# A change to a kernel

A Trainium2 kernel in Tile for eight cores. Each change is traced through the code before it is run; then its result is given, and at the end why.

## The inputs

From the reference program:

~~~python
kernel_name = 'mk_seq_postln_d1_jaxref_r8_30e129'
~~~

The reference program's inputs, by name, type and shape, before any split over the cores:

~~~text
L0_attn_x: bfloat16 [16, 512, 128]
L0_attn_w_qkv: bfloat16 [128, 384]
L0_attn_b_qkv: bfloat16 [384]
L0_attn_w_proj: bfloat16 [128, 128]
L0_attn_b_proj: bfloat16 [128]
L0_ffn_attn_nw: bfloat16 [128]
L0_ffn_attn_nb: bfloat16 [128]
L0_ffn_wg: bfloat16 [128, 8]
L0_ffn_inter_w: bfloat16 [8, 128, 512]
L0_ffn_inter_b: bfloat16 [8, 512]
L0_ffn_output_w: bfloat16 [8, 512, 128]
L0_ffn_output_b: bfloat16 [8, 128]
L0_ffn_res_inter_w: bfloat16 [128, 512]
L0_ffn_res_inter_b: bfloat16 [512]
L0_ffn_res_output_w: bfloat16 [512, 128]
L0_ffn_res_output_b: bfloat16 [128]
L0_ffn_res_coef: bfloat16 [128, 2]
~~~

## The kernel

This version passes the check below.

~~~python
import math
from contextlib import ExitStack, nullcontext
import concourse.tile as tile
from concourse import bass, mybir
from concourse.libnrt import (
    PhysicalAddress,
    get_dma_mask_from_physical,
    logical_to_physical_core_id,
)
F32 = mybir.dt.float32
BF = mybir.dt.bfloat16
F16 = mybir.dt.float16
I32 = mybir.dt.int32
ALU = mybir.AluOpType
AF = mybir.ActivationFunctionType
AX = mybir.AxisListType
NE = 8
NB = 15
ND = NB - NE
SL = NB * 64
CAP = 1024
ISQ = 128.0 ** -0.5
GROUP = [list(range(8))]
def input_shard_spec():
    cores = ("core_a", "core_b", "hbm")
    return {"L0_attn_x": (cores, None, None), "L0_ffn_inter_w": (cores, None, None),
            "L0_ffn_inter_b": (cores, None), "L0_ffn_output_w": (cores, None, None)}
def kernel(tc, ins, outs):
    nc = tc.nc
    V, S, G, PE, SP = nc.vector, nc.scalar, nc.gpsimd, nc.tensor, nc.sync
    out = outs[0]
    x = ins["L0_attn_x"]
    pid = nc.vector.partition_id()
    with ExitStack() as es:
        cp = es.enter_context(tc.tile_pool(name="const", bufs=1))
        wp = es.enter_context(tc.tile_pool(name="work", bufs=2))
        pp = es.enter_context(tc.psum_pool(name="ps", bufs=4))
        def ct(shape, dt, name):
            return cp.tile(shape, dt, name=name)
        def wt(shape, dt, name, bufs=None):
            return wp.tile(shape, dt, name=name)
        def ps(b, shape=(128, 512), dt=F32):
            return pp.tile(list(shape), dt, name=f"ps{b}", bufs=2 if b == "x" else 3)
        cnt_mine = ct([16, NE], F32, "cnt_mine")
        cnt_all = ct([16, 8, NE], F32, "cnt_all")
        recv = ct([128, 8, 2, 512], BF, "recv")
        xb = [ct([128, 4, 128], BF, f"xb{b}") for b in range(2)]
        SP.dma_start(out=xb[0][:], in_=x[0].rearrange("(p j) d -> p j d", j=4))
        wqkv = ct([128, 384], BF, "wqkv")
        S.dma_start(out=wqkv[:], in_=ins["L0_attn_w_qkv"][:, :])
        wpj = ct([128, 128], BF, "wpj")
        S.dma_start(out=wpj[:], in_=ins["L0_attn_w_proj"][:, :])
        bcol = ct([128, 3], BF, "bcol")
        SP.dma_start(out=bcol[:], in_=ins["L0_attn_b_qkv"].rearrange("(c p) -> p c", p=128))
        bprow = ct([1, 128], BF, "bprow")
        S.dma_start(out=bprow[:], in_=ins["L0_attn_b_proj"].rearrange("(o d) -> o d", o=1))
        SP.dma_start(out=xb[1][:], in_=x[1].rearrange("(p j) d -> p j d", j=4))
        ncol = ct([128, 2], BF, "ncol")
        SP.dma_start(out=ncol[:, 0:1], in_=ins["L0_ffn_attn_nw"].rearrange("(p o) -> p o", o=1))
        SP.dma_start(out=ncol[:, 1:2], in_=ins["L0_ffn_attn_nb"].rearrange("(p o) -> p o", o=1))
        w1r = ct([128, 512], BF, "w1r")
        SP.dma_start(out=w1r[:], in_=ins["L0_ffn_inter_w"][0])
        b1 = ct([1, 512], BF, "b1")
        SP.dma_start(out=b1[:], in_=ins["L0_ffn_inter_b"][:, :])
        Wm = ct([128, 1024], BF, "Wm")
        S.dma_start(out=Wm[:, 512:1024].rearrange("p (c m) -> p c m", c=4),
                    in_=ins["L0_ffn_output_w"][0].rearrange("(c p) m -> p c m", p=128))
        W = ct([128, NE, 1024], BF, "W")
        Wf = W[:].rearrange("p e i -> p (e i)")
        wgc = ct([128, 10], BF, "wgc")
        SP.dma_start(out=wgc[:, 0:8], in_=ins["L0_ffn_wg"][:, :])
        SP.dma_start(out=wgc[:, 8:10], in_=ins["L0_ffn_res_coef"][:, :])
        rb1 = ct([1, 512], BF, "rb1")
        SP.dma_start(out=rb1[:], in_=ins["L0_ffn_res_inter_b"].rearrange("(o d) -> o d", o=1))
        rw1r = ct([128, 512], BF, "rw1r")
        SP.dma_start(out=rw1r[:], in_=ins["L0_ffn_res_inter_w"][:, :])
        onesbf = ct([128, 128], BF, "onesbf")
        V.memset(onesbf[:], 1.0)
        identbf = ct([128, 128], BF, "identbf")
        G.affine_select(out=identbf[:], in_=onesbf[:], pattern=[[1, 128]], compare_op=ALU.is_equal,
                        fill=0.0, base=0, channel_multiplier=-1)
        ident32 = ct([128, 128], F32, "ident32")
        V.tensor_copy(ident32[:], identbf[:])
        ident16 = ct([128, 128], F16, "ident16")
        V.tensor_copy(ident16[:], identbf[:])
        ones32 = ct([16, 128], F32, "ones32")
        V.memset(ones32[:], 1.0 / 16.0)
        epsc = ct([128, 3], F32, "epsc")
        V.memset(epsc[:, 0:1], 1e-5)
        V.memset(epsc[:, 1:2], 1e-17)
        V.memset(epsc[:, 2:3], -math.log(2.0))
        avg32 = ct([128, 128], F32, "avg32")
        V.memset(avg32[:], 1.0 / 128.0)
        m64 = ct([128, NE], F32, "m64")
        V.memset(m64[:], -64.0)
        erank = ct([128, NE], F32, "erank")
        G.iota(erank[:], pattern=[[-1, NE]], base=NE, channel_multiplier=0, allow_small_or_imprecise_dtypes=True)
        lstrict = ct([128, 128], BF, "lstrict")
        G.affine_select(out=lstrict[:], in_=onesbf[:], pattern=[[1, 128]], compare_op=ALU.is_gt,
                        fill=0.0, base=0, channel_multiplier=-1)
        lincl = ct([128, 128], BF, "lincl")
        G.affine_select(out=lincl[:], in_=onesbf[:], pattern=[[1, 128]], compare_op=ALU.is_ge,
                        fill=0.0, base=0, channel_multiplier=-1)
        def late_setup():
            with tc.issue_after(state[0]["wgf"].ins):
                G.dma_start(out=rw2[:], in_=ins["L0_ffn_res_output_w"].rearrange("(c p) m -> p c m", p=128))
                G.iota(e64[:], pattern=[[64, NE]], base=0, channel_multiplier=0, allow_small_or_imprecise_dtypes=True)
                G.iota(kend[:], pattern=[[64, ND], [-64, NE]], base=448 - 64, channel_multiplier=0,
                       allow_small_or_imprecise_dtypes=True)
                G.iota(pidx[:], pattern=[[0, 1]], base=0, channel_multiplier=1, allow_small_or_imprecise_dtypes=True)
                G.iota(iota_s[:], pattern=[[1, SL]], base=0, channel_multiplier=0, allow_small_or_imprecise_dtypes=True)
                G.iota(sidx[:], pattern=[[128, 8]], base=0, channel_multiplier=1, allow_small_or_imprecise_dtypes=True)
                G.dma_start(out=rb2[:], in_=ins["L0_ffn_res_output_b"].rearrange("(o d) -> o d", o=1))
                G.dma_start(out=b2[0:8, :], in_=ins["L0_ffn_output_b"][:, :])
                for b in range(2):
                    state[b]["eoT1"] = wt([128, 512], BF, "eoT1")
                    G.memset(state[b]["eoT1"][:, 448:512], 0.0)
                G.memset(mhalf[:], -0.5)
                G.memset(phalf[:], 0.5)
                G.memset(rtab[:, 0:8], 1.0)
                G.memset(rtab[:, 8:16], 0.0)
        rw1 = ct([128, 512], BF, "rw1")
        rw2 = ct([128, 4, 128], BF, "rw2")
        rb2 = ct([1, 128], BF, "rb2")
        rb2b = ct([128, 128], F32, "rb2b")
        b2 = ct([128, 128], BF, "b2")
        V.memset(b2[:], 0.0)
        iota_s = ct([128, SL], F16, "iota_s")
        sidx = ct([128, 8], F32, "sidx")
        kend = ct([128, ND, NE], F32, "kend")
        e64 = ct([128, NE], F32, "e64")
        pidx = ct([128, 1], F32, "pidx")
        mhalf = ct([128, 8], F32, "mhalf")
        phalf = ct([128, 8], F32, "phalf")
        rtab = ct([16, 16], F32, "rtab")
        ncf = ct([128, 2], F32, "ncf")
        nw, nb = ncf[:, 0:1], ncf[:, 1:2]
        dcol = ct([128, 1], F32, "dcol")
        fa = ct([128, 128], BF, "fa")
        avgbf = ct([1, 128], BF, "avgbf")
        V.memset(avgbf[:], 1.0 / 128)
        mv_all = ct([128, 2, 4, 2], F32, "mv_all")
        L_all = ct([128, 2, 4, 10], F32, "L_all")
        m8_all = ct([128, 2, 4], F32, "m8_all")
        wgf = ct([128, 10], F32, "wgf")
        wgn = ct([128, 10], F32, "wgn")
        lb = ct([128, 10], F32, "lb")
        S.preload_act_table_set("natural_log_exp_and_others")
        wT = ct([128, 3, 128], BF, "wT")
        p0 = ps("x", (128, 3, 128), BF)
        for i in range(3):
            PE.transpose(p0[:, i], wqkv[:, i * 128:(i + 1) * 128], identbf[:])
        V.tensor_copy(wT[:], p0[:])
        p1 = ps("x", (128, 512))
        PE.matmul(p1[:, 0:128], lhsT=wT[:, 0], rhs=wT[:, 1], start=True, stop=True)
        PE.matmul(p1[:, 128:256], lhsT=wT[:, 2], rhs=wpj[:], start=True, stop=True)
        mq16 = ct([128, 128], F16, "mq16")
        wvp16 = ct([128, 128], F16, "wvp16")
        cb = ct([128, 1], F32, "cb")
        cvb = ct([128, 128], F32, "cvb")
        V.tensor_copy(mq16[:], p1[:, 0:128])
        S.copy(wvp16[:], p1[:, 128:256])
        p2 = ps("x", (128, 512))
        PE.matmul(p2[:, 256:257], lhsT=wT[:, 1], rhs=bcol[:, 0:1], start=True, stop=True)
        V.tensor_copy(cb[:], p2[:, 256:257])
        PE.matmul(p2[:, 384:512], lhsT=bcol[:, 2:3].to_broadcast([128, 128]), rhs=wpj[:], start=True, stop=False)
        PE.matmul(p2[:, 384:512], lhsT=onesbf[0:1, :], rhs=bprow[:], start=False, stop=True)
        V.tensor_copy(cvb[:], p2[:, 384:512])
        state = [dict(), dict()]
        order = dict(prev=None, cur=None)
        def section(after=None):
            order["prev"] = after or order["cur"]
        def mm(*args, **kw):
            with tc.issue_after(order["prev"].ins) if order["prev"] else nullcontext():
                order["cur"] = PE.matmul(*args, **kw)
            return order["cur"]
        def tr(*args, **kw):
            with tc.issue_after(order["prev"].ins) if order["prev"] else nullcontext():
                order["cur"] = PE.transpose(*args, **kw)
            return order["cur"]
        def scores(b):
            st = state[b]
            xT = wt([128, 512], F16, "xT")
            pt = ps(b, (128, 512), BF)
            for j in range(4):
                PE.transpose(pt[:, j * 128:(j + 1) * 128], xb[b][:, j], identbf[:])
            V.tensor_copy(xT[:], pt[:])
            g16 = wt([128, 512], F16, "g16")
            pg = ps(b)
            PE.matmul(pg[:], lhsT=mq16[:], rhs=xT[:], start=True, stop=True)
            S.activation(g16[:], pg[:], AF.Identity, bias=cb[:])
            v16 = wt([128, 4, 129], F16, "v16")
            V.memset(v16[:, :, 128:129], 1.0)
            nmax = wt([128, 4], BF, "nmax")
            for q in range(4):
                if q == 3 and b == 0:
                    project_v(0, xT, v16, st["pq"][2])
                pq = ps(b)
                with tc.issue_after(state[0]["pq"][2].ins) if b else nullcontext():
                    st.setdefault("pq", []).append(
                        PE.matmul(pq[:], lhsT=g16[:, q * 128:(q + 1) * 128], rhs=xT[:], start=True, stop=True))
                with tc.issue_after(state[0]["last_max"].ins) if b else nullcontext():
                    st["last_max"] = V.tensor_reduce(nmax[:, q:q + 1], pq[:], axis=AX.X, op=ALU.max, negate=True)
            st.update(xT=xT, g16=g16, v16=v16, nmax=nmax)
        def project_v(b, xT, v16, after):
            pv = ps("x", (128, 4, 128))
            with tc.issue_after(after.ins):
                for k in range(4):
                    PE.matmul(pv[:, k], lhsT=xT[:, k * 128:(k + 1) * 128], rhs=wvp16[:], start=True, stop=True)
            S.copy(v16[:, :, 0:128], pv[:])
        def softmax(b):
            st = state[b]
            xT, g16, v16, nmax = st["xT"], st["g16"], st["v16"], st["nmax"]
            pT = wt([128, 4, 512], F16, "pT")
            for k in range(4):
                pk = ps(b)
                h = k - 2
                with tc.issue_after(state[0]["yT_t"][h].ins if b else state[1]["pq"][3].ins) if h + b > 0 and h >= 0 else nullcontext():
                    PE.matmul(pk[:], lhsT=xT[:, k * 128:(k + 1) * 128], rhs=g16[:], start=True, stop=False)
                for q in range(4):
                    st["last_pk"] = PE.matmul(pk[:, q * 128:(q + 1) * 128], lhsT=nmax[:, q:q + 1].to_broadcast([128, 128]),
                                              rhs=identbf[:], start=False, stop=(q == 3))
                with tc.issue_after(state[0]["rr_exp"].ins) if b and h >= 0 else nullcontext():
                    st["last_exp"] = S.activation(pT[:, k], pk[:], AF.Exp, scale=ISQ)
            st["pT"] = pT
        def values(b):
            st = state[b]
            pT, v16, xcv = st["pT"], st["v16"], st["xcv_t"]
            y = wt([128, 4, 128], F32, "y")
            rs = wt([128, 4], F32, "rs")
            bst = wt([128, 4, 6], F32, "bst")
            mv = mv_all[:, b]
            for h in range(2):
                pa = ps(b, (128, 2, 256))
                for i in range(2):
                    j = 2 * h + i
                    for k in range(4):
                        with tc.issue_after(state[0]["yT_t"][1].ins) if b else nullcontext():
                            PE.matmul(pa[:, i, 0:129], lhsT=pT[:, k, j * 128:(j + 1) * 128], rhs=v16[:, k],
                                      start=(k == 0), stop=(k == 3))
                V.reciprocal(rs[:, 2 * h:2 * h + 2], pa[:, :, 128])
                for i in range(2):
                    j = 2 * h + i
                    V.scalar_tensor_tensor(y[:, j], pa[:, i, 0:128], rs[:, j:j + 1], xcv[:, j],
                                           op0=ALU.mult, op1=ALU.add)
                    V.bn_stats(bst[:, j], y[:, j])
                    st["last_aggr"] = V.bn_aggr(mv[:, j], bst[:, j])
            st.update(y=y, mv=mv)
        def logits(b):
            st = state[b]
            y, mv = st["y"], st["mv"]
            lv = wt([128, 4], F32, "lv")
            rr = wt([128, 4], F32, "rr")
            if b == 0:
                S.activation(lv[:], mv[:, :, 1], AF.Ln, bias=epsc[:, 1:2])
                st["rr_exp"] = S.activation(rr[:], lv[:], AF.Exp, scale=-0.5)
            else:
                G.tensor_scalar(lv[:], mv[:, :, 1], 1e-17, None, op0=ALU.add)
                G.tensor_tensor(rr[:], lv[:], mhalf[:, 0:4], op=ALU.pow)
            yT = wt([128, 512], F32, "yT")
            st["yT_t"], st["yT_copy"] = [], []
            for h in range(2):
                py = ps(b, (128, 2, 128))
                for i in range(2):
                    t = PE.transpose(py[:, i], y[:, 2 * h + i], ident32[:])
                st["yT_t"].append(t)
                st["yT_copy"].append(S.copy(yT[:, h * 256:(h + 1) * 256], py[:].rearrange("p j t -> p (j t)")))
            pl = ps(b, (128, 4, 10))
            for j in range(4):
                with tc.issue_after(order["cur"].ins) if b else nullcontext():
                    PE.matmul(pl[:, j], lhsT=yT[:, j * 128:(j + 1) * 128], rhs=wgn[:], start=True, stop=True)
            st.update(rr=rr, pl=pl)
        def standardize(b):
            st = state[b]
            mv, y, rr = st["mv"], st["y"], st["rr"]
            nm1 = wt([128, 4], F32, "nm1")
            G.tensor_tensor(nm1[:], mv[:, :, 0], rr[:], op=ALU.mult)
            G.tensor_scalar(nm1[:], nm1[:], -1.0, 1.0, op0=ALU.mult, op1=ALU.add)
            z16 = wt([128, 4, 128], BF, "z16")
            for j in (0, 1) if b == 0 else ():
                with tc.issue_after(state[1]["last_exp"].ins):
                    S.activation(z16[:, j], y[:, j], AF.Identity, bias=nm1[:, j:j + 1], scale=rr[:, j:j + 1])
            for j in (2, 3) if b == 0 else range(4):
                st["z16_last"] = G.tensor_scalar(z16[:, j], y[:, j], rr[:, j:j + 1], nm1[:, j:j + 1], op0=ALU.mult, op1=ALU.add)
            st["z16"] = z16
        def transpose_z(b):
            st = state[b]
            pz = ps(b, (128, 512), BF)
            for j in range(4):
                PE.transpose(pz[:, j * 128:(j + 1) * 128], st["z16"][:, j], identbf[:])
            aT16 = wt([128, 512], BF, "aT16")
            S.copy(aT16[:], pz[:])
            st["aT16"] = aT16
        def fold_n():
            G.tensor_copy(ncf[:], ncol[:])
            G.tensor_tensor(dcol[:], nb, nw, op=ALU.subtract)
            G.tensor_scalar(dcol[:], dcol[:], 1.0 / 128, None, op0=ALU.mult)
            fa_ = G.tensor_scalar(fa[:], identbf[:], nw, dcol[:], op0=ALU.mult, op1=ALU.add)
            with tc.issue_after(fa_.ins):
                for b in range(2):
                    state[b]["xcv_t"] = wt([128, 4, 128], F32, "xcv")
                    state[b]["xcv"] = G.tensor_tensor(state[b]["xcv_t"][:], xb[b][:],
                                                      cvb[:].unsqueeze(1).to_broadcast([128, 4, 128]), op=ALU.add)
            with tc.issue_after(state[1]["xcv"].ins):
                state[0]["wgf"] = G.tensor_scalar(wgf[:], wgc[:], nw, None, op0=ALU.mult)
        def fold_g():
            pw = ps("x", (128, 2, 10))
            with tc.issue_after(state[0]["last_pk"].ins):
                PE.matmul(pw[:, 0], lhsT=avg32[:], rhs=wgf[:], start=True, stop=True)
                PE.matmul(pw[:, 1], lhsT=ncol[:, 1:2].to_broadcast([128, 128]), rhs=wgc[:], start=True, stop=True)
            with tc.issue_after(state[0]["last_max"].ins):
                V.tensor_tensor(wgn[:], wgf[:], pw[:, 0], op=ALU.subtract)
                V.tensor_copy(lb[:], pw[:, 1])
        def fold_w(dst, w, b, after, after2=None):
            pf = ps("x")
            with tc.issue_after(after.ins):
                PE.matmul(pf[:], lhsT=fa[:], rhs=w, start=True, stop=False)
                PE.matmul(pf[:], lhsT=avgbf[:], rhs=b, start=False, stop=True)
            with tc.issue_after(after2.ins) if after2 else nullcontext():
                S.copy(dst, pf[:])
        def routing(b):
            st = state[b]
            L = L_all[:, b]
            V.tensor_tensor(L, st["pl"][:], st["rr"][:].unsqueeze(2).to_broadcast([128, 4, 10]), op=ALU.mult)
            V.tensor_tensor(L, L, lb[:].unsqueeze(1).to_broadcast([128, 4, 10]), op=ALU.add)
            L8 = L[:, :, 0:8]
            m8 = m8_all[:, b]
            V.tensor_reduce(m8, L8, axis=AX.X, op=ALU.max)
            m8b = m8.unsqueeze(2).to_broadcast([128, 4, 8])
            er = erank[:].unsqueeze(1).to_broadcast([128, 4, 8])
            t1 = wt([128, 4, 8], F32, "t1")
            V.tensor_tensor(t1[:], L8, m8b, op=ALU.is_equal)
            V.tensor_tensor(t1[:], t1[:], er, op=ALU.mult)
            ix = wt([128, 4], F32, "ix")
            V.tensor_reduce(ix[:], t1[:], axis=AX.X, op=ALU.max)
            mask = wt([128, 4, 8], BF, "mask")
            V.tensor_tensor(mask[:], er, ix[:].unsqueeze(2).to_broadcast([128, 4, 8]), op=ALU.is_equal)
            pc = ps(b, (128, 5, 8))
            if b:
                section(state[0]["l1"][2])
            for ji in range(4):
                (mm if b else PE.matmul)(pc[:, 4], lhsT=onesbf[:], rhs=mask[:, ji], start=(ji == 0), stop=(ji == 3))
            for jo in range(4):
                for ji in range(4):
                    (mm if b else PE.matmul)(pc[:, jo], lhsT=(lincl if ji < jo else lstrict)[:], rhs=mask[:, ji],
                              start=(ji == 0), stop=(ji == 3))
            loc = pc[:, 0:4]
            em = wt([128, 4], F32, "em")
            V.tensor_scalar(em[:], ix[:], -64.0, 512.0, op0=ALU.mult, op1=ALU.add)
            pad = wt([128, NE], I32, "pad")
            V.tensor_scalar(pad[:], pc[:, 4], -1.0, 63.0, op0=ALU.add, op1=ALU.max)
            V.tensor_scalar(pad[:], pad[:], -64, None, op0=ALU.bitwise_and)
            dd = wt([128, NE + 1], F32, "dd")
            V.memset(dd[:, 0:1], 448.0)
            V.tensor_tensor_scan(dd[:, 1:NE + 1], m64[:], pad[:], 448.0, op0=ALU.add, op1=ALU.add)
            bc = lambda t: t.unsqueeze(1).to_broadcast([128, 4, 8])
            t3 = wt([128, 4, 8], F32, "t3")
            V.tensor_tensor(t3[:], mask[:], loc, op=ALU.mult)
            rank = wt([128, 4], F32, "rank")
            V.tensor_reduce(rank[:], t3[:], axis=AX.X, op=ALU.add)
            t2 = wt([128, 4, 8], F32, "t2")
            V.tensor_tensor(t2[:], mask[:], bc(dd[:, 0:NE]), op=ALU.mult)
            dm = wt([128, 4], F32, "dm")
            V.tensor_reduce(dm[:], t2[:], axis=AX.X, op=ALU.add)
            V.tensor_tensor(em[:], em[:], rank[:], op=ALU.add)
            pos = wt([128, 4], F32, "pos")
            V.scalar_tensor_tensor(pos[:], rank[:], 64.0, dm[:], op0=ALU.is_ge, op1=ALU.mult)
            V.tensor_tensor(pos[:], pos[:], em[:], op=ALU.add)
            pos16 = wt([128, 4], F16, "pos16")
            V.tensor_copy(pos16[:], pos[:])
            cmp = wt([128, ND, NE], F32, "cmp")
            V.tensor_tensor(cmp[:], kend[:], dd[:, 1:NE + 1].unsqueeze(1).to_broadcast([128, ND, NE]), op=ALU.is_ge)
            ebs = wt([128, ND], F32, "ebs")
            V.tensor_reduce(ebs[:], cmp[:], axis=AX.X, op=ALU.add)
            ebi = wt([1, 8], I32, "ebi")
            V.tensor_scalar(ebi[:, 0:ND], ebs[0:1, :], 7.0, None, op0=ALU.min)
            wov = wt([128, ND, 1024], BF, "wov")
            for k in range(ND):
                q = G if b and k < 3 else SP
                reg = q.value_load(ebi[0:1, k:k + 1], min_val=0, max_val=7)
                q.dma_start(out=wov[:, k], in_=Wf[:, bass.ds(reg * 1024, 1024)])
            pb = ps(b)
            for j in range(4):
                PE.matmul(pb[:, j * 128:(j + 1) * 128], lhsT=pos16[:, j:j + 1].to_broadcast([128, 128]),
                          rhs=ident16[:], start=True, stop=True)
            posb = wt([128, 512], F16, "posb")
            S.copy(posb[:], pb[:])
            e1 = wt([128, NB], BF, "e1")
            G.tensor_copy(e1[:, 0:8], identbf[:, 0:8])
            G.tensor_scalar(e1[:, 8:NB], ebs[:], 7.0, pidx[:], op0=ALU.min, op1=ALU.is_equal)
            cnt = wt([128, NE], F32, "cnt")
            S.copy(cnt[:], pc[:, 4])
            st.update(mask=mask, cnt=cnt, rank=rank, wov=wov, e1=e1, posb=posb, pos=pos, P=wt([128, 4, SL], BF, "P"))
        def build_p(b, g):
            st = state[b]
            lo, hi = ((0, 512), (512, SL))[g]
            for j in range(4):
                with tc.issue_after(state[1]["last_aggr"].ins) if g else nullcontext():
                    st["last_P"] = V.tensor_scalar(st["P"][:, j, lo:hi], iota_s[:, lo:hi], st["pos"][:, j:j + 1], None,
                                                   op0=ALU.is_equal)
        def gate():
            L = L_all[:].rearrange("p b j e -> p (b j) e")
            mv = mv_all[:].rearrange("p b j t -> p (b j) t")
            m8 = m8_all[:].rearrange("p b j -> p (b j)")
            lv = ct([128, 8], F32, "lv8")
            sd = ct([128, 8], F32, "sd")
            with tc.issue_after(state[1]["z16_last"].ins):
                G.tensor_scalar(lv[:], mv[:, :, 1], 0.25, 0.25e-5, op0=ALU.mult, op1=ALU.add)
                G.tensor_tensor(sd[:], lv[:], phalf[:], op=ALU.pow)
            ef = ct([128, 8], F32, "ef")
            with tc.issue_after(state[1]["z16_last"].ins):
                G.tensor_scalar(ef[:], mv[:, :, 1], 1e-5 / 4, 1e-10 / 4, op0=ALU.mult, op1=ALU.add)
            sub = ct([128, 8, 10], F32, "sub")
            G.tensor_tensor(sub[:, :, 0:8], L[:, :, 0:8], m8.unsqueeze(2).to_broadcast([128, 8, 8]), op=ALU.subtract)
            m2 = ct([128, 8], F32, "m2")
            den = ct([128, 8, 10], F32, "den")
            gs = ct([128, 2, 8], F32, "gs")
            with tc.issue_after(state[1]["last_P"].ins):
                V.tensor_tensor(m2[:], L[:, :, 8], L[:, :, 9], op=ALU.max)
                V.tensor_tensor(sub[:, :, 8:10], L[:, :, 8:10], m2[:].unsqueeze(2).to_broadcast([128, 8, 2]),
                                op=ALU.subtract)
                with tc.issue_after(state[1]["gelu_set"].ins):
                    S.activation(sub[:], sub[:], AF.Tanh, scale=0.5)
                V.tensor_scalar(den[:], sub[:], -1.0, 1.0, op0=ALU.mult, op1=ALU.add)
                V.reciprocal(den[:], den[:])
                V.scalar_tensor_tensor(sub[:], sub[:], 1.0, den[:], op0=ALU.add, op1=ALU.mult)
                V.tensor_reduce(gs[:, 0], sub[:, :, 0:8], axis=AX.X, op=ALU.add)
                V.tensor_reduce(gs[:, 1], sub[:, :, 8:10], axis=AX.X, op=ALU.add)
                V.reciprocal(gs[:], gs[:])
            g1 = ct([128, 2, 8], F32, "g1")
            G.tensor_tensor(g1[:], gs[:], sd[:].unsqueeze(1).to_broadcast([128, 2, 8]), op=ALU.mult)
            c0 = ct([128, 8], F32, "c0")
            G.tensor_tensor(c0[:], sub[:, :, 8], g1[:, 1], op=ALU.mult)
            c1 = ct([128, 8], F32, "c1")
            G.tensor_tensor(c1[:], sub[:, :, 9], g1[:, 1], op=ALU.mult)
            state[1]["pool_last"] = G.tensor_tensor(c1[:], c1[:], gs[:, 0], op=ALU.mult)
            for b in range(2):
                state[b].update(c0=c0[:, 4 * b:4 * b + 4], c1=c1[:, 4 * b:4 * b + 4], ef=ef[:, 4 * b:4 * b + 4])
        def build_c(b):
            st = state[b]
            C = wt([128, 8, 512], BF, "C")
            for s in range(8):
                with tc.issue_after(state[1]["last_P"].ins):
                    V.tensor_scalar(C[:, s], st["posb"][:], sidx[:, s:s + 1], None, op0=ALU.is_equal)
            st["C"] = C
        def gather(b, g):
            section()
            st = state[b]
            if g == 0:
                st["xdT"] = wt([128, SL], BF, "xdT")
            lo, hi = ((0, 512), (512, SL))[g]
            xdT, P = st["xdT"], st["P"]
            px = ps(b)
            for j in range(4):
                mm(px[:, 0:hi - lo], lhsT=st["z16"][:, j], rhs=P[:, j, lo:hi], start=(j == 0), stop=(j == 3))
            if b == 0:
                S.copy(xdT[:, lo:hi], px[:, 0:hi - lo])
            else:
                V.tensor_copy(xdT[:, lo:hi], px[:, 0:hi - lo])
        def expert_bias(b):
            section()
            st = state[b]
            pb2 = ps("x", (128, NB))
            mm(pb2[:], lhsT=b2[:], rhs=st["e1"][:], start=True, stop=True)
            st["b2e"] = wt([128, NB], F32, "b2e")
            S.copy(st["b2e"][:], pb2[:])
        def layer1(b, g):
            section()
            st = state[b]
            k0, k1 = (0, NE) if g == 0 else (NE, NB)
            wsrc = W if g == 0 else st["wov"]
            hT = wt([128, 4, 512], BF, f"hT{g}")
            st["hT", g] = hT
            n = k1 - k0
            for c in range(4):
                ph = ps(b)
                for i in range(n):
                    last = mm(ph[:, i * 64:(i + 1) * 64], lhsT=wsrc[:, i, c * 128:(c + 1) * 128],
                              rhs=st["xdT"][:, (k0 + i) * 64:(k0 + i + 1) * 64], start=True, stop=True)
                st.setdefault("l1", []).append(last)
                with tc.issue_after(state[1]["gelu_set"].ins):
                    st["last_gelu"] = S.activation(hT[:, c, 0:n * 64], ph[:, 0:n * 64], AF.Gelu_apprx_tanh)
        def layer2(b, g):
            section()
            st = state[b]
            hT = st["hT", g]
            k0, k1 = (0, NE) if g == 0 else (NE, NB)
            n = k1 - k0
            wsrc = W if g == 0 else st["wov"]
            po = ps(b, (128, n, 64))
            for i in range(n):
                for c in range(4):
                    mm(po[:, i], lhsT=wsrc[:, i, 512 + c * 128:640 + c * 128],
                       rhs=hT[:, c, i * 64:(i + 1) * 64], start=(c == 0), stop=(c == 3))
            if g == 0:
                eoT = wt([128, 512], BF, "eoT0")
            else:
                eoT = st["eoT1"]
            st["eoT", g] = eoT
            V.tensor_tensor(eoT[:, 0:n * 64].rearrange("p (k s) -> p k s", s=64), po[:],
                            st["b2e"][:, k0:k1].unsqueeze(2).to_broadcast([128, n, 64]), op=ALU.add)
        def untranspose(b, g):
            section()
            st = state[b]
            eo = wt([128, 4, 128], BF, f"eo{g}")
            st["eo", g] = eo
            pe = ps(b, (128, 4, 128), BF)
            for s in range(4):
                tr(pe[:, s], st["eoT", g][:, s * 128:(s + 1) * 128], identbf[:])
            V.tensor_copy(eo[:], pe[:])
        def resmlp_in(b, cs=range(4)):
            st = state[b]
            if b:
                section()
            if cs[0] == 0:
                st["hr"] = wt([128, 4, 512], BF, "hr")
            hr = st["hr"]
            for c in cs:
                ph = ps("x")
                (mm if b else PE.matmul)(ph[:], lhsT=rw1[:, c * 128:(c + 1) * 128], rhs=st["aT16"][:], start=True, stop=True)
                with tc.issue_after(state[1]["gelu_set"].ins):
                    S.activation(hr[:, c], ph[:], AF.Gelu_apprx_tanh)
        def resmlp_out(b):
            st = state[b]
            hr = st["hr"]
            section()
            pr = ps("x", (128, 4, 128))
            for j in range(4):
                for c in range(4):
                    mm(pr[:, j], lhsT=hr[:, c, j * 128:(j + 1) * 128], rhs=rw2[:, c], start=(c == 0), stop=(c == 3))
            st["pr"] = pr
        def residual(b):
            st = state[b]
            pr = st["pr"]
            t = wt([128, 4, 128], F32, "tmix")
            yc = wt([128, 4, 128], F32, "yc")
            G.tensor_tensor(yc[:], rb2b[:].unsqueeze(1).to_broadcast([128, 4, 128]),
                            st["c0"].unsqueeze(2).to_broadcast([128, 4, 128]), op=ALU.mult)
            G.tensor_tensor(yc[:], yc[:], st["y"][:], op=ALU.add)
            for j in range(4):
                S.activation(t[:, j], pr[:, j], AF.Identity, scale=st["c0"][:, j:j + 1])
                G.tensor_tensor(t[:, j], t[:, j], yc[:, j], op=ALU.add)
            st["t"] = t
        def combine_mm(b, g):
            section()
            st = state[b]
            if g == 0:
                st["pm"] = [ps(0, (128, 2, 128)) for h in range(2)]
            for j in range(4):
                for s in range(4 * g, 4 * g + 4):
                    mm(st["pm"][j // 2][:, j % 2], lhsT=st["C"][:, s, j * 128:(j + 1) * 128], rhs=st["eo", g][:, s % 4],
                       start=(s == 0 and j % 2 == 0), stop=(s == 7 and j % 2 == 1))
        def combine(b, off):
            st = state[b]
            mask, pm = st["mask"], st["pm"]
            t6 = wt([128, 4, 8], F32, "t6")
            V.tensor_tensor(t6[:], mask[:], off.unsqueeze(1).to_broadcast([128, 4, 8]), op=ALU.mult)
            gl = wt([128, 4], F32, "gl")
            V.tensor_reduce(gl[:], t6[:], axis=AX.X, op=ALU.add)
            V.tensor_tensor(gl[:], gl[:], st["rank"][:], op=ALU.add)
            cm = wt([128, 4], F32, "cm")
            V.scalar_tensor_tensor(cm[:], gl[:], float(CAP), st["c1"], op0=ALU.is_lt, op1=ALU.mult)
            o = wt([128, 4, 128], F32, "o")
            bst = wt([128, 4, 6], F32, "bst2")
            mv = wt([128, 4, 2], F32, "mv2")
            rr = wt([128, 4], F32, "rr2")
            vv = wt([128, 4], F32, "vv2")
            o16 = recv[:, 0, b].rearrange("p (j d) -> p j d", j=4)
            nm = wt([128, 4], F32, "nm2")
            for j0, j1 in ((0, 2), (2, 4)):
                hs = slice(j0, j1)
                for j in range(j0, j1):
                    V.scalar_tensor_tensor(o[:, j], pm[j // 2][:, j % 2], cm[:, j:j + 1], st["t"][:, j],
                                           op0=ALU.mult, op1=ALU.add)
                    V.bn_stats(bst[:, j], o[:, j])
                    V.bn_aggr(mv[:, j], bst[:, j])
                V.tensor_tensor(vv[:, hs], mv[:, hs, 1], st["ef"][:, hs], op=ALU.add)
                if b == 0:
                    G.tensor_tensor(rr[:, hs], vv[:, hs], mhalf[:, 0:2], op=ALU.pow)
                else:
                    if j0 == 0:
                        with tc.issue_after(st["last_gelu"].ins):
                            ln_set = S.preload_act_table_set("natural_log_exp_and_others")
                    with tc.issue_after(ln_set.ins):
                        S.activation(vv[:, hs], vv[:, hs], AF.Ln)
                        S.activation(rr[:, hs], vv[:, hs], AF.Exp, scale=-0.5)
                if b == 0:
                    G.tensor_tensor(nm[:, hs], mv[:, hs, 0], rr[:, hs], op=ALU.mult)
                    G.tensor_scalar(nm[:, hs], nm[:, hs], -1.0, None, op0=ALU.mult)
                else:
                    V.scalar_tensor_tensor(nm[:, hs], mv[:, hs, 0], -1.0, rr[:, hs], op0=ALU.mult, op1=ALU.mult)
                for j in range(j0, j1):
                    if j % 2 == 0 or b == 0:
                        S.activation(o16[:, j], o[:, j], AF.Identity, bias=nm[:, j:j + 1], scale=rr[:, j:j + 1])
                    else:
                        V.tensor_scalar(o16[:, j], o[:, j], mv[:, j, 0:1], rr[:, j:j + 1], op0=ALU.subtract, op1=ALU.mult)
        def send(b, j0, j1, i, cc):
            lo, hi = j0 * 128, j1 * 128
            sem = cc.sems[i]
            for arm in tc.SwitchCoreId([mybir.EngineType.Pool, mybir.EngineType.SP], n=128):
                r = arm.logical % 8
                base = arm.logical - r
                if r == 0:
                    srcs = 0
                    for k in range(1, 8):
                        src = logical_to_physical_core_id(base + k, arm.node_id_4)
                        srcs += get_dma_mask_from_physical(src, int(arm) % 128).bit_count()
                    cc.wait_inc(sem, srcs, acquire=[recv[:, 1:8, b, lo:hi]])
                    SP.dma_start(
                        out=out.rearrange("(r b) (p f) d -> b p r (f d)", b=2, p=128)[b][:, :, lo:hi],
                        in_=recv[:, :, b, lo:hi])
                else:
                    dst = logical_to_physical_core_id(base, arm.node_id_4)
                    pa = PhysicalAddress.from_phys(dst, node_id=arm.node_id_4)
                    cc.remote_dma(recv[:, r, b, lo:hi], recv[:, 0, b, lo:hi], remote_sem=sem, pid=pa.pnc,
                                  routing_id=pa.rid, dma_engine_mask=get_dma_mask_from_physical(int(arm) % 128, dst))
        with tc.collective(replica_groups=GROUP, shared_outs=[cnt_all[:], recv[:], W[:]], sems=6) as cc:
            fold_n()
            late_setup()
            scores(0)
            scores(1)
            softmax(0)
            project_v(1, state[1]["xT"], state[1]["v16"], state[0]["last_pk"])
            fold_w(Wm[:, 0:512], w1r[:], b1[:], state[0]["last_pk"])
            inc = cc.remote_dma_broadcast_einops(W[:], Wm[:], remote_sem=cc.sems[1], repeat="R p f -> S p R f")
            cc.wait_inc(cc.sems[1], inc, acquire=[W[:]])
            fold_g()
            fold_w(rw1[:], rw1r[:], rb1[:], state[0]["last_pk"], state[0]["last_exp"])
            values(0)
            logits(0)
            softmax(1)
            standardize(0)
            transpose_z(0)
            routing(0)
            values(1)
            build_p(0, 0)
            gather(0, 0)
            prb = ps("x", (128, 128))
            PE.matmul(prb[:], lhsT=onesbf[0:1, :], rhs=rb2[:], start=True, stop=True)
            S.copy(rb2b[:], prb[:])
            with tc.issue_after(state[1]["last_exp"].ins), tc.issue_after(state[0]["rr_exp"].ins), \
                    tc.issue_after(state[0]["yT_copy"][1].ins):
                state[1]["gelu_set"] = S.preload_act_table_set("gelu_apprx_tanh_and_others")
            logits(1)
            resmlp_in(0)
            expert_bias(0)
            layer1(0, 0)
            standardize(1)
            transpose_z(1)
            build_p(0, 1)
            routing(1)
            build_p(1, 0)
            build_p(1, 1)
            V.tensor_tensor(cnt_mine[:], state[0]["cnt"][0:16, :], state[1]["cnt"][0:16, :], op=ALU.add)
            inc = cc.remote_dma_broadcast_einops(cnt_all[:], cnt_mine[:], remote_sem=cc.sems[0], repeat="R p f -> S p R f")
            cc.wait_inc(cc.sems[0], inc, acquire=[cnt_all[:]])
            layer2(0, 0)
            gather(0, 1)
            resmlp_in(1, (0, 1))
            gather(1, 0)
            untranspose(0, 0)
            layer1(0, 1)
            gate()
            resmlp_in(1, (2, 3))
            layer1(1, 0)
            expert_bias(1)
            layer2(0, 1)
            resmlp_out(0)
            residual(0)
            gather(1, 1)
            build_c(0)
            sel = wt([16, 8, NE], F32, "sel")
            V.tensor_tensor(sel[:], cnt_all[:], rtab[:, bass.ds(8 - pid, 8)].unsqueeze(2).to_broadcast([16, 8, NE]), op=ALU.mult)
            pre = wt([16, NE], F32, "pre")
            V.tensor_reduce(pre[:], sel[:].rearrange("p r e -> p e r"), axis=AX.X, op=ALU.add)
            pf = ps("x", (128, NE))
            PE.matmul(pf[:], lhsT=ones32[:], rhs=pre[:], start=True, stop=True)
            off0 = wt([128, NE], F32, "off0")
            V.tensor_copy(off0[:], pf[:])
            off1 = wt([128, NE], F32, "off1")
            V.tensor_tensor(off1[:], off0[:], state[0]["cnt"][:], op=ALU.add)
            untranspose(0, 1)
            layer1(1, 1)
            combine_mm(0, 0)
            combine_mm(0, 1)
            layer2(1, 0)
            combine(0, off0[:])
            resmlp_out(1)
            residual(1)
            layer2(1, 1)
            untranspose(1, 0)
            untranspose(1, 1)
            build_c(1)
            send(0, 0, 2, 2, cc)
            send(0, 2, 4, 3, cc)
            combine_mm(1, 0)
            combine_mm(1, 1)
            combine(1, off1[:])
            send(1, 0, 2, 4, cc)
            send(1, 2, 4, 5, cc)
~~~

## The check

Each version is built for the chip and then run in the instruction-level simulator with its race detector on. The run must end, and the outputs must be finite and agree with the reference within bounds. A version can fail by a data race, a semaphore race, a deadlock, NaN or inf, wrong values, a read of memory that it has not written, or a refusal by the build. The simulator fills memory that was never written with NaN and refuses most reads of bytes that still belong to an earlier tile. Tile gives a tile its slot at its first write; tiles of one tag take their slots in the order in which the code first writes them, while other ready work may be reordered; a deadlock over slots is found when the kernel is built. The race detector takes semaphore waits and drains, with what follows from them, as order. Queue order serves between TensorE's matmuls and transposes, except in the row-tile case below; on another engine it does not order a compute instruction's write after an earlier compute instruction's read, whatever the distance. It also counts as data races, when nothing orders them, two engines on one PSUM bank and 32-partition quadrant, reads included; two matmuls from different row tiles of one tiling mode into one bank and quadrant; and two Pool instructions in which different Q7 cores both read or both write the same 16 partitions, the cores being counted from each operand's start partition. A wait on an engine's compute instruction covers its earlier compute instructions. Most reads of SBUF or PSUM bytes last written under another tensor's name are refused, padding included.

## Change 1, to the kernel above

~~~diff
--- before.py
+++ after.py
@@ -287,7 +287,8 @@
             st = state[b]
             pz = ps(b, (128, 512), BF)
             for j in range(4):
-                PE.transpose(pz[:, j * 128:(j + 1) * 128], st["z16"][:, j], identbf[:])
+                with tc.issue_after(state[0]["l1"][2].ins) if b else nullcontext():
+                    PE.transpose(pz[:, j * 128:(j + 1) * 128], st["z16"][:, j], identbf[:])
             aT16 = wt([128, 512], BF, "aT16")
             S.copy(aT16[:], pz[:])
             st["aT16"] = aT16
@@ -318,7 +319,7 @@
                 PE.matmul(pf[:], lhsT=avgbf[:], rhs=b, start=False, stop=True)
             with tc.issue_after(after2.ins) if after2 else nullcontext():
                 S.copy(dst, pf[:])
-        def routing(b):
+        def routing(b, after_mask=None):
             st = state[b]
             L = L_all[:, b]
             V.tensor_tensor(L, st["pl"][:], st["rr"][:].unsqueeze(2).to_broadcast([128, 4, 10]), op=ALU.mult)
@@ -335,6 +336,8 @@
             V.tensor_reduce(ix[:], t1[:], axis=AX.X, op=ALU.max)
             mask = wt([128, 4, 8], BF, "mask")
             V.tensor_tensor(mask[:], er, ix[:].unsqueeze(2).to_broadcast([128, 4, 8]), op=ALU.is_equal)
+            if after_mask:
+                after_mask()
             pc = ps(b, (128, 5, 8))
             if b:
                 section(state[0]["l1"][2])
@@ -398,50 +401,53 @@
                 with tc.issue_after(state[1]["last_aggr"].ins) if g else nullcontext():
                     st["last_P"] = V.tensor_scalar(st["P"][:, j, lo:hi], iota_s[:, lo:hi], st["pos"][:, j:j + 1], None,
                                                    op0=ALU.is_equal)
-        def gate():
+        def gate_in():
             L = L_all[:].rearrange("p b j e -> p (b j) e")
             mv = mv_all[:].rearrange("p b j t -> p (b j) t")
             m8 = m8_all[:].rearrange("p b j -> p (b j)")
-            lv = ct([128, 8], F32, "lv8")
-            sd = ct([128, 8], F32, "sd")
+            sub = ct([128, 8, 9], F32, "sub")
             with tc.issue_after(state[1]["z16_last"].ins):
+                G.tensor_tensor(sub[:, :, 0:8], L[:, :, 0:8], m8.unsqueeze(2).to_broadcast([128, 8, 8]), op=ALU.subtract)
+                G.tensor_tensor(sub[:, :, 8], L[:, :, 8], L[:, :, 9], op=ALU.subtract)
+                th = ct([128, 8, 9], F32, "th")
+                with tc.issue_after(state[1]["gelu_set"].ins):
+                    S.activation(th[:], sub[:], AF.Tanh, scale=0.5)
+                lv = ct([128, 8], F32, "lv8")
+                sd = ct([128, 8], F32, "sd")
                 G.tensor_scalar(lv[:], mv[:, :, 1], 0.25, 0.25e-5, op0=ALU.mult, op1=ALU.add)
                 G.tensor_tensor(sd[:], lv[:], phalf[:], op=ALU.pow)
-            ef = ct([128, 8], F32, "ef")
-            with tc.issue_after(state[1]["z16_last"].ins):
+                ef = ct([128, 8], F32, "ef")
                 G.tensor_scalar(ef[:], mv[:, :, 1], 1e-5 / 4, 1e-10 / 4, op0=ALU.mult, op1=ALU.add)
-            sub = ct([128, 8, 10], F32, "sub")
-            G.tensor_tensor(sub[:, :, 0:8], L[:, :, 0:8], m8.unsqueeze(2).to_broadcast([128, 8, 8]), op=ALU.subtract)
-            m2 = ct([128, 8], F32, "m2")
-            den = ct([128, 8, 10], F32, "den")
-            gs = ct([128, 2, 8], F32, "gs")
+                c0 = ct([128, 8], F32, "c0")
+                G.tensor_scalar(c0[:], th[:, :, 8], 0.5, 0.5, op0=ALU.mult, op1=ALU.add)
+                G.tensor_tensor(c0[:], c0[:], sd[:], op=ALU.mult)
+                c1 = ct([128, 8], F32, "c1")
+                G.tensor_scalar(c1[:], th[:, :, 8], -0.5, 0.5, op0=ALU.mult, op1=ALU.add)
+                G.tensor_tensor(c1[:], c1[:], sd[:], op=ALU.mult)
+            for b in range(2):
+                state[b].update(c0=c0[:, 4 * b:4 * b + 4], ef=ef[:, 4 * b:4 * b + 4])
+            state[1]["gate"] = th, c1
+        def gate_out():
+            th, c1 = state[1]["gate"]
+            t8 = th[:, :, 0:8]
+            den = ct([128, 8, 8], F32, "den")
+            gs = ct([128, 8], F32, "gs")
+            c1g = ct([128, 8], F32, "c1g")
             with tc.issue_after(state[1]["last_P"].ins):
-                V.tensor_tensor(m2[:], L[:, :, 8], L[:, :, 9], op=ALU.max)
-                V.tensor_tensor(sub[:, :, 8:10], L[:, :, 8:10], m2[:].unsqueeze(2).to_broadcast([128, 8, 2]),
-                                op=ALU.subtract)
-                with tc.issue_after(state[1]["gelu_set"].ins):
-                    S.activation(sub[:], sub[:], AF.Tanh, scale=0.5)
-                V.tensor_scalar(den[:], sub[:], -1.0, 1.0, op0=ALU.mult, op1=ALU.add)
+                V.tensor_scalar(den[:], t8, -1.0, 1.0, op0=ALU.mult, op1=ALU.add)
                 V.reciprocal(den[:], den[:])
-                V.scalar_tensor_tensor(sub[:], sub[:], 1.0, den[:], op0=ALU.add, op1=ALU.mult)
-                V.tensor_reduce(gs[:, 0], sub[:, :, 0:8], axis=AX.X, op=ALU.add)
-                V.tensor_reduce(gs[:, 1], sub[:, :, 8:10], axis=AX.X, op=ALU.add)
+                V.scalar_tensor_tensor(den[:], t8, 1.0, den[:], op0=ALU.add, op1=ALU.mult)
+                V.tensor_reduce(gs[:], den[:], axis=AX.X, op=ALU.add)
                 V.reciprocal(gs[:], gs[:])
-            g1 = ct([128, 2, 8], F32, "g1")
-            G.tensor_tensor(g1[:], gs[:], sd[:].unsqueeze(1).to_broadcast([128, 2, 8]), op=ALU.mult)
-            c0 = ct([128, 8], F32, "c0")
-            G.tensor_tensor(c0[:], sub[:, :, 8], g1[:, 1], op=ALU.mult)
-            c1 = ct([128, 8], F32, "c1")
-            G.tensor_tensor(c1[:], sub[:, :, 9], g1[:, 1], op=ALU.mult)
-            state[1]["pool_last"] = G.tensor_tensor(c1[:], c1[:], gs[:, 0], op=ALU.mult)
+                V.tensor_tensor(c1g[:], c1[:], gs[:], op=ALU.mult)
             for b in range(2):
-                state[b].update(c0=c0[:, 4 * b:4 * b + 4], c1=c1[:, 4 * b:4 * b + 4], ef=ef[:, 4 * b:4 * b + 4])
+                state[b]["c1"] = c1g[:, 4 * b:4 * b + 4]
         def build_c(b):
             st = state[b]
             C = wt([128, 8, 512], BF, "C")
             for s in range(8):
                 with tc.issue_after(state[1]["last_P"].ins):
-                    V.tensor_scalar(C[:, s], st["posb"][:], sidx[:, s:s + 1], None, op0=ALU.is_equal)
+                    (G if s == 7 else V).tensor_scalar(C[:, s], st["posb"][:], sidx[:, s:s + 1], None, op0=ALU.is_equal)
             st["C"] = C
         def gather(b, g):
             section()
@@ -507,7 +513,10 @@
             pe = ps(b, (128, 4, 128), BF)
             for s in range(4):
                 tr(pe[:, s], st["eoT", g][:, s * 128:(s + 1) * 128], identbf[:])
-            V.tensor_copy(eo[:], pe[:])
+            if b == 1 and g == 0:
+                S.copy(eo[:], pe[:])
+            else:
+                V.tensor_copy(eo[:], pe[:])
         def resmlp_in(b, cs=range(4)):
             st = state[b]
             if b:
@@ -520,6 +529,13 @@
                 (mm if b else PE.matmul)(ph[:], lhsT=rw1[:, c * 128:(c + 1) * 128], rhs=st["aT16"][:], start=True, stop=True)
                 with tc.issue_after(state[1]["gelu_set"].ins):
                     S.activation(hr[:, c], ph[:], AF.Gelu_apprx_tanh)
+        def residual_in(b):
+            st = state[b]
+            yc = wt([128, 4, 128], F32, "yc")
+            G.tensor_tensor(yc[:], rb2b[:].unsqueeze(1).to_broadcast([128, 4, 128]),
+                            st["c0"].unsqueeze(2).to_broadcast([128, 4, 128]), op=ALU.mult)
+            G.tensor_tensor(yc[:], yc[:], st["y"][:], op=ALU.add)
+            st["yc"] = yc
         def resmlp_out(b):
             st = state[b]
             hr = st["hr"]
@@ -533,10 +549,7 @@
             st = state[b]
             pr = st["pr"]
             t = wt([128, 4, 128], F32, "tmix")
-            yc = wt([128, 4, 128], F32, "yc")
-            G.tensor_tensor(yc[:], rb2b[:].unsqueeze(1).to_broadcast([128, 4, 128]),
-                            st["c0"].unsqueeze(2).to_broadcast([128, 4, 128]), op=ALU.mult)
-            G.tensor_tensor(yc[:], yc[:], st["y"][:], op=ALU.add)
+            yc = st["yc"]
             for j in range(4):
                 S.activation(t[:, j], pr[:, j], AF.Identity, scale=st["c0"][:, j:j + 1])
                 G.tensor_tensor(t[:, j], t[:, j], yc[:, j], op=ALU.add)
@@ -648,21 +661,23 @@
             standardize(1)
             transpose_z(1)
             build_p(0, 1)
-            routing(1)
+            routing(1, gate_in)
             build_p(1, 0)
             build_p(1, 1)
             V.tensor_tensor(cnt_mine[:], state[0]["cnt"][0:16, :], state[1]["cnt"][0:16, :], op=ALU.add)
             inc = cc.remote_dma_broadcast_einops(cnt_all[:], cnt_mine[:], remote_sem=cc.sems[0], repeat="R p f -> S p R f")
             cc.wait_inc(cc.sems[0], inc, acquire=[cnt_all[:]])
             layer2(0, 0)
+            residual_in(0)
             gather(0, 1)
             resmlp_in(1, (0, 1))
             gather(1, 0)
             untranspose(0, 0)
             layer1(0, 1)
-            gate()
+            gate_out()
             resmlp_in(1, (2, 3))
             layer1(1, 0)
+            residual_in(1)
             expert_bias(1)
             layer2(0, 1)
             resmlp_out(0)
~~~

### Trace

1. Hunks in order.
 - `transpose_z`: for `b=1`, four transposes into a `ps1` tile gain an edge to `state[0]["l1"][2]`.
 - `routing`: gains a callback `after_mask`, called between the `mask` write and the `pc` tile.
 - `gate` splits into `gate_in` and `gate_out`. `sub` becomes [128,8,9], `th` and `c1g` are new, `den` and `gs` shrink, and `m2`, `g1` and `pool_last` go.
 - `build_c`: `s == 7` moves to Pool.
 - `untranspose(1, 0)`: evacuation moves to ScalarE.
 - `residual_in`: `yc` is built earlier and stored in `st["yc"]`; `residual` reads it.
 - Main body: call sites change.

2. `transpose_z`. Does `l1` exist when read? `layer1(0, 0)` precedes `transpose_z(1)` in the body and appends one entry for each c=0..3, so index 2 exists. With `b=0` the conditional never evaluates the lookup. Can the edge close a cycle through slots? `pz(1)` comes after `pl(1)` and before `pc(1)` in tag `ps1`, which has 3 slots. `l1[2]` writes the third `ph` of batch 0 in tag `ps0`; it needs `xdT` of `gather(0, 0)`, `W`, and earlier `ps0` slots released by their readers; the gelus in its chain follow `gelu_set`. `gelu_set` follows `state[1]["last_exp"]`, `rr_exp` and `yT_copy[1]`, none of which reads `pz(1)`. The `section()` chain before it runs through `expert_bias(0)` in tag `x`, whose slots are released by gelus of `resmlp_in(0)`, which need `aT16` of batch 0. No link leads back to batch 1's `pz`, so the edge points strictly backwards.

3. The callback. `routing(0)` passes nothing; `routing(1, gate_in)` calls after `mask`. At that point `L_all[:, 0]`, `m8_all[:, 0]` come from `routing(0)` and the batch 1 halves from the lines just above. `mv_all` was filled in `values(0)` and `values(1)`. `z16_last` of state 1 was set in `standardize(1)`, `gelu_set` before `logits(1)`. `phalf` was set by `G.memset` in `late_setup`. The callback issues no `mm`, so `order` is unchanged when `section(state[0]["l1"][2])` runs.

4. `gate_in` bytes. `sub[:, :, 0:8]` and `sub[:, :, 8]` are both written on Pool, 9 of 9 columns, before `S.activation(th[:], sub[:], AF.Tanh, scale=0.5)` reads all nine. Does ScalarE read half-written data? Both writes are tracked tile accesses traced before the read, so it gets waits on them. `th` is full before `th[:, :, 8]` is read. Each in-place step such as `G.tensor_tensor(c0[:], c0[:], sd[:])` reads what its own predecessor wrote on the same 128 partitions, so each Q7 core stays on its own 16. All operands are SBUF, legal for Pool.

5. Arithmetic. The earlier form gave p0 = e8/(e8+e9), with exp built as (1+t)/(1−t). Now d = L8 − L9, and 0.5·tanh(d/2)+0.5 = 1/(1+e^−d) = p0, while −0.5·tanh+0.5 = p1. For d=0 both are 0.5; for large d p1 tends to 0 with absolute error near fp32 rounding. Old `c0` = p0·sd, new the same. Old `c1` = p1·sd·gs0; new `c1g` = `c1`·`gs` with `gs` = 1/Σ(1+t)/(1−t) over eight columns, and `c1` = p1·sd. They match. `den` = 1−t lies in [1,2] because `sub[0:8]` ≤ 0, so no reciprocal of zero; at least one term of the sum is 1.

6. `gate_out`. `V.scalar_tensor_tensor(den[:], t8, 1.0, den[:], ...)` writes onto its second input with the same elements, elementwise at equal addresses. `t8` is a strided view of `th`, nine per row, only read. `V.tensor_tensor(c1g[:], c1[:], gs[:])` reads the Pool-written `c1`; a cross-engine wait follows from the tile access. `last_P` of state 1 was set by `build_p(1, 1)`, before the call. `pool_last` was only assigned in the printed code, so its removal drops no wait.

7. Do consumers find their names? `residual_in(0)` stands after `layer2(0, 0)`, where `c0` was stored inside `routing(1)`; `rb2b` was copied from `prb` earlier; `y` is live. `st["ef"]` is read in `combine`, set in `gate_in`. `st["c1"]` is set in `gate_out` for both b=0 and b=1, before `combine(0, ...)`. `residual(0)` and `residual(1)` read `st["yc"]` set by the two `residual_in` calls. Tag `yc` has 2 slots for 2 tiles, so an early write waits for nobody; the same holds for `y`.

8. Could Pool stall for ever waiting for `th`? Pool's `c0` line waits for ScalarE's Tanh, which waits for `sub`, `gelu_set` and earlier ScalarE work. Earlier ScalarE work may include gelus of `layer1(0, 0)`, gated by the remote `W` write. The `W` broadcast is traced before all of this and sends only `Wm`; no core's `Wm` depends on `cnt_all` or on the gate. The three `value_load` DMAs of `routing(1)` on Pool follow from local data. No cross-core loop forms. Is the table set right? Tanh keeps its edge to `gelu_set`, as the old Tanh had, and now appears earlier in program order, farther from `ln_set`, which follows the last gelu of batch 1. Results of Tanh feed `c1`, hence `vv`, ahead of the Ln.

9. `build_c` on Pool for `s == 7`: input `posb` in fp16, pointer scalar `sidx[:, 7:8]` fp32 written by `G.iota`, output BF. All are SBUF and the op is `is_equal`; `e1` already is made by a Pool `tensor_scalar` with a pointer scalar and that op. The `issue_after(last_P)` names a VectorE instruction, so it adds no edge to the Pool one; is anything then unordered? `posb` comes from `S.copy`, a tracked read, and `C[:, 7]` is disjoint from the other seven stripes. Tag `C` has 2 slots for 2 tiles. `combine_mm` reads all eight and waits for both engines.

10. `untranspose(1, 0)`: `S.copy(eo[:], pe[:])` reads a PSUM tile in BF and writes SBUF. The Trainium skill says ScalarE reads PSUM in any dtype. One bank, written by four transposes, read by one engine; the next tile in that slot waits for the reader's release. `eo` is read by `combine_mm(1, 0)` afterwards.

11. Space: const grows by `th` 288 and `c1g` 32, and loses 64 of `den`, 32 of `sub`, 32 of `gs`, 32 of `m2`, 64 of `g1`: about 96 bytes a partition. `yc` keeps its tag and shape. PSUM tags are unchanged.

12. Weighing: no dangling name, unwritten byte or backward edge was found. The riskiest new access is Pool's read of `th[:, :, 8]` inside `routing(1)`; it closes by the tracked write of `th` on ScalarE, whose only preconditions precede it. The new Pool stripe of `C` is next, closed by disjoint columns and tracked reads. The forecast is that the version passes.

Verdict before the run: it passes the check (chance of passing: 87 in 100).

### Result

The version passed the check.

## Why change 1 passed

A near version read memory that it had not written, or went out of bounds:

~~~text
concourse.bass_interp.WorkerFailure: Worker process crashed during simulation: 2 (exit code 1), 5 (exit code 1), 6 (exit code 1), 8 (exit code 1)
Worker 2 raised RuntimeError: Attempt to read data for sbuf tensor L_all_181 (id: 52) accessed memory that's partially uninitialized
(The other workers' errors are in this exception's `raised`, and on stderr.)
~~~

From that version to this one:

~~~diff
--- before.py
+++ after.py
@@ -320,5 +320,5 @@
             with tc.issue_after(after2.ins) if after2 else nullcontext():
                 S.copy(dst, pf[:])
-        def routing(b):
+        def routing(b, after_mask=None):
             st = state[b]
             L = L_all[:, b]
@@ -337,4 +337,6 @@
             mask = wt([128, 4, 8], BF, "mask")
             V.tensor_tensor(mask[:], er, ix[:].unsqueeze(2).to_broadcast([128, 4, 8]), op=ALU.is_equal)
+            if after_mask:
+                after_mask()
             pc = ps(b, (128, 5, 8))
             if b:
@@ -425,6 +427,7 @@
             for b in range(2):
                 state[b].update(c0=c0[:, 4 * b:4 * b + 4], ef=ef[:, 4 * b:4 * b + 4])
-            return th, c1
-        def gate_out(th, c1):
+            state[1]["gate"] = th, c1
+        def gate_out():
+            th, c1 = state[1]["gate"]
             t8 = th[:, :, 0:8]
             den = ct([128, 8, 8], F32, "den")
@@ -659,6 +662,5 @@
             transpose_z(1)
             build_p(0, 1)
-            th, c1 = gate_in()
-            routing(1)
+            routing(1, gate_in)
             build_p(1, 0)
             build_p(1, 1)
@@ -673,5 +675,5 @@
             untranspose(0, 0)
             layer1(0, 1)
-            gate_out(th, c1)
+            gate_out()
             resmlp_in(1, (2, 3))
             layer1(1, 0)
~~~

The easiest place to break was where the gate's inputs are read. `gate_in` subtracts over all of `L_all` and `m8_all`, both batches, through `L = L_all[:].rearrange("p b j e -> p (b j) e")`. The batch 1 half is written only inside `routing(1)`, by the two `V.tensor_tensor(L, ...)` lines and by `V.tensor_reduce(m8, L8, ...)`.

The line that keeps it right is `after_mask()`, placed after the `mask` write and reached through `routing(1, gate_in)`. By then both halves have been written in the traced code, so Tile records the Pool subtractions as reads of earlier writes and makes them wait.

The near version called `th, c1 = gate_in()` one line before `routing(1)`. Only `L_all[:, 0]` had been written, so there was no earlier batch 1 write for the read to depend on. Its message says so: a read of `L_all_181` touched memory that is "partially uninitialized". The reader is likely the first `sub` subtraction; the message names no instruction.

The rule is in the code and in Tile: a read's dependency runs from writes already traced, so a read traced before its writer does not wait for that writer. The other changed accesses hold by the same tracking.

On a chip. No chip run of this version is shown, and a pass in the simulator leaves that open.

The trace in hindsight. The forecast was right. Step 3 decided it: it placed the callback after the batch 1 writes of `L_all` and `m8_all`.

Step 9 is right that the block "adds no edge to the Pool one": `issue_after` adds its NoSync edge only from instructions traced on the named instruction's own engine, and `last_P` is a VectorE instruction. The order that matters for the Pool stripe comes from the tracked `posb`, `sidx` and `C`.

Step 12 called Pool's read of `th[:, :, 8]` the riskiest access; the near version's run shows that the read of `L_all` was. Step 11's 96 bytes recounts: 288 + 32 − 64 − 32 − 32 − 32 − 64 = 96.

Step 8 is false in "follow from local data": only the register of those three Pool DMAs is local, and their source `Wf` is the `W` that the peers fill. Its conclusion stands, since that broadcast sends only each core's `Wm`, which depends on neither `cnt_all` nor the gate. The pass settles step 8's doubt about a stall, in the simulator.

To carry over. When a block that reads a buffer shared by both batches is moved earlier, check that every slice it reads is written by a line traced before the new call, since Tile orders a read only after writes already traced.
